# A change to a kernel

A Trainium2 kernel in raw Bass. Each change is traced through the code before it is run; then its result is given, and at the end why.

## The inputs

From the reference program:

~~~python
kernel_name = 'mk_sandwich_d1_jaxref_r4_c83c6a'
~~~

The reference program's inputs, by name, type and shape:

~~~text
L0_attn_x: float32 [1, 4096, 512]
L0_attn_A_log: float32 [512, 16]
L0_attn_D_skip: float32 [512]
L0_attn_W_x: float32 [512, 96]
L0_attn_W_dt: float32 [64, 512]
L0_attn_b_dt: float32 [512]
L0_ffn_gate_w: float32 [512, 8]
L0_ffn_w1: float32 [8, 512, 2048]
L0_ffn_b1: float32 [8, 2048]
L0_ffn_w2: float32 [8, 2048, 512]
L0_ffn_b2: float32 [8, 512]
L0_ffn_wd: float32 [8, 512, 32]
L0_ffn_wu: float32 [8, 32, 512]
L0_ffn_sw1: float32 [512, 2048]
L0_ffn_sb1: float32 [2048]
L0_ffn_sw2: float32 [2048, 512]
L0_ffn_sb2: float32 [512]
L0_ffn_swd: float32 [512, 32]
L0_ffn_swu: float32 [32, 512]
~~~

## The kernel

This version passes the check below. Parts that the changes do not touch are left out, as marked.

~~~python
from contextlib import ExitStack
import concourse.bass as bass
from concourse import mybir
F32 = mybir.dt.float32
F32R = mybir.dt.float32r
I32 = mybir.dt.int32
ALU = mybir.AluOpType
ACT = mybir.ActivationFunctionType
AXX = mybir.AxisListType.X
P = 128
T, D = 4096, 512
NS, RANK = 16, 64
DT = D // P
CH = 512
CT = CH // P
NCH = T // CH
NT = T // P
E, K = 8, 2
CAP = int(T * 1.25 / E)
SLOTS = K * CAP
FF, LR = 4 * D, 32
FC = FF // P
# ... lines 23 to 26 left out
def after(eng, sem, value):
    if isinstance(value, int) and value <= 0:
        return
    eng.wait_ge(sem, value)
# ... lines 31 to 33 left out
def prepare(nc, sem, const, early, x, A_log, D_skip, W_x, W_dt, b_dt, dt_d, dtx_d, bc_d, xT_d):
    ident, A_neg, eps, Dg = const["ident"], const["A_neg"], const["eps"], const["Dg"]
    NX = RANK + 2 * NS
    XR = 3
    with ExitStack() as ctx:
        def sb(name, shape, dt=F32):
            return ctx.enter_context(nc.sbuf_tensor(name, shape, dt))
# ... lines 41 to 46 left out
        half = sb("a_minus_half", [P, CT])
# ... lines 48 to 51 left out
        u, w1, low, lg = (sb(n, [P, DT, CH]) for n in ("a_u", "a_w1", "a_low", "a_lg"))
        dt, dx = ring("a_dt", 2, [P, DT, CH]), ring("a_dx", 2, [P, DT, CH])
        psT = [ctx.enter_context(nc.psum_tensor(f"a_psT{q}", [P, CH], F32)) for q in range(2)]
        psX = ctx.enter_context(nc.psum_tensor("a_psX", [P, CH], F32))
        psZ = ctx.enter_context(nc.psum_tensor("a_psZ", [P, DT, CH], F32))
# ... lines 57 to 65 left out
        s_az, s_u, s_w1, s_lg, s_low, s_r, s_dt, s_dx = (
# ... lines 67 to 70 left out
        def steps(lead, lag):
            return range(-lead, NCH + lag)
        @block.sync
        def _(sp):
# ... lines 75 to 122 left out
        def _(pool):
# ... lines 124 to 142 left out
        def _(act):
# ... lines 144 to 190 left out
        def _(dve):
# ... lines 192 to 239 left out
        def _(pe):
            def turn(c):
                pe.wait_ge(s_xn, (c + 1) * CT)
                for d in range(DT):
                    after(pe, s_xnT, c * DT + d - 1)
                    for t in range(CT):
                        last = nc.tensor.transpose(psT[d % 2][:, t * P:(t + 1) * P],
                                                   xn[c % XR][:, t, d * P:(d + 1) * P], ident[:, :])
                    last.then_inc(s_xT, 1)
            def step_size(c):
                pe.wait_ge(s_xpT, c + 1)
                after(pe, s_r, c)
                for d in range(DT):
                    last = nc.tensor.matmul(psZ[:, d, :], wdt[:, d * P:(d + 1) * P], xpT[c % 2][:, :],
                                            start=True, stop=True)
                last.then_inc(s_z, 1)
            def project(c):
                after(pe, s_xpT, c)
                for d in range(DT):
                    pe.wait_ge(s_xnT, c * DT + d + 1)
                    last = nc.tensor.matmul(psX[0:NX, :], wx[:, d, :], xnT[c % XR][:, d, :],
                                            start=(d == 0), stop=(d == DT - 1))
                last.then_inc(s_xp, 1)
# ... lines 263 to 283 left out
NU = NS * DT
U_RING, PR_RING = 6, 5
U_LEAD = 5
J = FC + 1
BT = 4
FB = T // (BT * P) - 1
# ... lines 290 to 306 left out
def mix(nc, sem, const, early, x, dt_d, dtx_d, bc_d, xT_d, w, ws_d, lgT_d, x1_d, xt_d, sh_d):
    ident, A_neg, mv1, Dg = const["ident"], const["A_neg"], const["mv_x1"], const["Dg"]
# ... lines 309 to 311 left out
    with ExitStack() as ctx:
        def sb(name, shape, dt=F32):
            return ctx.enter_context(nc.sbuf_tensor(name, shape, dt))
# ... lines 315 to 329 left out
        carry, b1T = few[:, 0:NU], few[:, NU:NU + FC]
# ... lines 331 to 333 left out
        sd, rstd, nmr, sd2, rstd2, nmr2, half = (
            few[:, NU + FC + (14 + i) * CT:NU + FC + (15 + i) * CT] for i in range(7))
        psA = [ctx.enter_context(nc.psum_tensor(f"b_psA{q}", [P, CH], F32)) for q in range(2)]
        psY = ctx.enter_context(nc.psum_tensor("b_psY", [P, CT, P], F32))
        psH = ctx.enter_context(nc.psum_tensor("b_psH", [P, CH], F32))
        psS = [ctx.enter_context(nc.psum_tensor(f"b_psS{t}", [P, D], F32)) for t in range(BT)]
        s_c0, s_half = sem("b_carry_zero"), sem("b_minus_half")
        s_dA, s_u, s_h, s_cd, s_pd, s_y, s_yc = (
            sem(f"b_{n}") for n in ("dA", "u", "h", "carry", "hC", "y_added", "pass_added"))
        s_ys, s_st, s_mv, s_sd, s_rs, s_nm, s_yn, s_st2, s_mv1, s_sd2, s_rs2, s_nm2 = (
# ... lines 344 to 349 stand in the diff
        s_xn, s_T, s_xhi, s_xlo = (sem(f"b_{n}") for n in ("x_normed", "x_turned", "x_hi", "x_lo"))
        s_xt = [sem(f"b_xt_stored{q}") for q in range(2)]
        s_w1 = [sem(f"b_w1_loaded{k}") for k in range(W1_RING)]
        s_w2 = [sem(f"b_w2_loaded{k}") for k in range(W2_RING)]
        s_mm1, s_ev, s_g, s_h0a, s_h0, s_hh, s_hl, s_mm2, s_yev = (
# ... lines 355 to 361 left out
        s_whs, s_wls = ([sem(f"b_w_{n}_stored{q}") for q in range(2)] for n in ("hi", "lo"))
# ... lines 363 to 391 left out
        def _(sp):
# ... lines 393 to 482 left out
        def _(act):
# ... lines 484 to 554 left out
            def split_hi(i):
# ... lines 556 to 558 left out
                nc.scalar.copy(halves(hh, i), raw_pair(i)).then_inc(s_wh, 1)
            def static_hi():
                act.wait_ge(s_stat, 5 * 16)
                nc.scalar.copy(L1h[:, :, 0:L3].rearrange("p a (g n) -> p a g n", g=3),
                               wd_raw.unsqueeze(2).to_broadcast([P, DT, 3, LR])).then_inc(s_lhi, 1)
                nc.scalar.copy(L1h[:, :, L3:L3 + E], gate_raw).then_inc(s_lhi, 1)
                nc.scalar.copy(L2[:, :], wu_raw).then_inc(s_lhi, 1)
            for g in range(END):
# ... lines 567 to 571 left out
                if g == NU:
                    act.wait_ge(s_bias, 32)
                    nc.scalar.mul(b2bc[:, :], b2bc[:, :], SHARE).then_inc(s_b02, 1)
# ... lines 575 to 602 left out
        def _(dve):
            nc.vector.memset(carry[:, :], 0.0).then_inc(s_c0, 1)
            dve.wait_ge(s_c0, 1)
            def recur(g):
# ... lines 607 to 611 left out
                nc.vector.tensor_tensor_scan(psA[q][:, :], psA[q][:, :], u[g % U_RING][:, :],
                                             carry[:, k:k + 1], ALU.mult, ALU.add).then_inc(s_h, 1)
# ... lines 614 to 634 left out
            def x_lo(b, t):
                dve.wait_ge(s_xhi, b * BT + t + 1)
                cols = slice(t * P, (t + 1) * P)
                nc.vector.tensor_tensor(Xl[:, :, cols], psH[:, :].rearrange("p (a b) -> p a b", a=DT),
                                        Xh[:, :, cols].bitcast(F32), ALU.subtract).then_inc(s_xlo, 1)
            def low_rank_lo(b):
                dve.wait_ge(s_h0a, b + 1)
                third = slice(2 * LR, L3)
# ... lines 643 to 649 stand in the diff
                    dve.wait_ge(s_T, min(b + 2, FB + 1) * BT)
                    dve.wait_ge(s_xt[t - 2], min(b + 2, FB + 1) * (BT // 2) * 16)
                nc.vector.scalar_tensor_tensor(yst[t][:, :], psS[t][:, :], SHARE, b2bc[:, :], ALU.mult, ALU.add)\
                    .then_inc(s_yev, 1)
            def static_lo():
                dve.wait_ge(s_stat, 5 * 16)
                dve.wait_ge(s_lhi, 3)
                nc.vector.tensor_tensor(L1l[:, :, 0:L3].rearrange("p a (g n) -> p a g n", g=3),
                                        wd_raw.unsqueeze(2).to_broadcast([P, DT, 3, LR]),
                                        L1h[:, :, 0:L3].rearrange("p a (g n) -> p a g n", g=3).bitcast(F32),
                                        ALU.subtract).then_inc(s_llo, 1)
                nc.vector.tensor_tensor(L1l[:, :, L3:L3 + E], gate_raw, L1h[:, :, L3:L3 + E].bitcast(F32),
                                        ALU.subtract).then_inc(s_llo, 1)
                nc.vector.tensor_tensor(L2[LR:2 * LR, :], wu_raw[LR:2 * LR, :], L2[LR:2 * LR, :].bitcast(F32),
                                        ALU.subtract).then_inc(s_l2, 1)
# ... lines 665 to 690 left out
        def _(pool):
# ... lines 692 to 700 left out
            def h_lo(b, j):
# ... lines 702 to 706 left out
                nc.gpsimd.tensor_tensor(hl[:, o, :], hb[:, k, :], hh[:, o, :].bitcast(F32),
                                        ALU.subtract).then_inc(s_hl, 1)
            def inverse(c):
# ... lines 710 to 712 left out
                nc.gpsimd.tensor_scalar(nmr[:, :], mv[:, :, 0], -1.0, None, ALU.mult).then_inc(s_neg, 1)
                pool.wait_ge(s_sd, c + 1)
                nc.gpsimd.tensor_tensor(rstd[:, :], sd[:, :], half[:, :], ALU.pow).then_inc(s_rs, 1)
                pool.wait_ge(s_neg, c + 1)
                pool.wait_ge(s_rs, c + 1)
                nc.gpsimd.tensor_tensor(nmr[:, :], nmr[:, :], rstd[:, :], ALU.mult).then_inc(s_nm, 1)
# ... lines 719 to 723 left out
            def inverse_x1(b):
# ... lines 725 to 728 left out
                nc.gpsimd.tensor_scalar(nmr2[:, :], mv1[:, rows, 0], -1.0, None, ALU.mult).then_inc(s_neg2, 1)
                pool.wait_ge(s_sd2, b + 1)
                nc.gpsimd.tensor_tensor(rstd2[:, :], sd2[:, :], half[:, :], ALU.pow).then_inc(s_rs2, 1)
                pool.wait_ge(s_neg2, b + 1)
                pool.wait_ge(s_rs2, b + 1)
                nc.gpsimd.tensor_tensor(nmr2[:, :], nmr2[:, :], rstd2[:, :], ALU.mult).then_inc(s_nm2, 1)
# ... lines 735 to 759 left out
            def load_first():
# ... lines 761 to 763 left out
                for part, a in enumerate(const["weights"]["W1"]):
                    nc.gpsimd.dma_start(a[:, 0:AHEAD, :, :].rearrange("p j a f -> p j (a f)"),
                                        ws_d[0:AHEAD, :, part, :].rearrange("j p x -> p j x")).then_inc(s_first, 16)
            nc.gpsimd.memset(half[:, :], -0.5).then_inc(s_half, 1)
# ... lines 768 to 796 left out
        def _(pe):
            def add(g):
# ... lines 799 to 802 left out
                for t in range(CT):
                    last = nc.tensor.matmul(psY[:, t, :], pr[g % PR_RING][:, t * P:(t + 1) * P], ident[:, :],
                                            start=(n == 0 and t == 0), stop=False, is_transpose=True,
                                            skip_group_check=True)
                last.then_inc(s_y, 1)
            def add_skip(s):
                pe.wait_ge(s_sk, (s + 1) * 16)
                for t in range(CT):
                    last = nc.tensor.matmul(psY[:, t, :], sk[:, t * P:(t + 1) * P], Dg[:, s % DT, :],
                                            start=False, stop=True, skip_group_check=True)
                last.then_inc(s_yc, 1)
            def turn(b, t):
# ... lines 815 to 819 left out
                for d in range(DT):
                    last = nc.tensor.transpose(psH[:, d * P:(d + 1) * P], xn[t % 2][:, d * P:(d + 1) * P], ident[:, :])
                last.then_inc(s_T, 1)
            def up(b, j):
# ... lines 824 to 834 left out
                for d in range(DT):
                    for i, (a, v) in enumerate(((wh, Xh), (wh, Xl), (wl, Xh))):
                        last = nc.tensor.matmul(out, a[:, d, :], v[:, d, :],
                                                start=(d == 0 and i == 0), stop=(d == DT - 1 and i == 2))
                last.then_inc(s_mm1, 1)
            def down(b, j):
                if j == 0:
                    after(pe, s_yev, b * BT)
                    pe.wait_ge(s_h0, b + 1)
                    for t in range(BT):
                        last = nc.tensor.matmul(psS[t][:, :], hh0[:, t * P:(t + 1) * P], L2[:, :], start=True, stop=False)
                else:
# ... lines 847 to 849 left out
                    w2h, w2l = w2[n % W2_RING][:, 0, :], w2[n % W2_RING][:, 1, :]
                    for t in range(BT):
                        cols = slice(t * P, (t + 1) * P)
# ... lines 853 to 859 stand in the diff
                    if g % NS == NS - 1:
                        add_skip(g // NS)
# ... lines 862 to 873 left out
SB = T // (BT * P)
ST = SLOTS // P
# ... lines 876 to 879 left out
RING = 4
FRONT, FRONT_0 = (2, 6, 10, 14), (15, 16)
BATCH = 8
BATCHES = K * NT // BATCH
BATCH_AT = (6, 7, 8, 9, 10, 11, 12, 12)
PICKED = 4 + 6 * K
TRAIL = 2
REST_AT = (1, 3)
# ... lines 888 to 899 left out
def expert_weights(nc):
    spent, whole = ExitStack(), ExitStack()
    def sb(name, shape, dt, where):
        return where.enter_context(nc.sbuf_tensor(name, shape, dt))
# ... lines 904 to 911 left out
def experts(nc, sem, const, w, ws_d, lgT_d, x1_d, xt_d, acc_d, w_d, out_d):
    ident, eps, mv1 = const["ident"], const["eps"], const["mv_x1"]
    wgt = const["wgt"]
    with ExitStack() as ctx:
        def sb(name, shape, dt=F32, where=ctx):
            return where.enter_context(nc.sbuf_tensor(name, shape, dt))
# ... lines 918 to 931 left out
        raw = [sb(f"raw{q}", [P, 512]) for q in range(RING)]
# ... lines 933 to 938 left out
        RB = sb("RB", [P, K, NT, E], F32, rt)
        U, ones = sb("U", [P, P], F32, rt), sb("ones", [P, P], F32, rt)
        lg = sb("lg", [P, NT, E], F32, rt)
        m8, r8, w8 = sb("m8", [P, NT], F32, rt), sb("r8", [P, NT], F32, rt), sb("w8", [P, E], F32, rt)
        mx, pos = sb("mx", [P, K, NT], F32, rt), sb("pos", [P, K, NT], F32, rt)
        tok, tok_f = sb("tok", [P, NT], I32, rt), sb("tok_f", [P, NT], F32, rt)
# ... lines 945 to 947 left out
        high1 = sb("high_one_hot", [P, 2, BATCH, E * ST], F32R, rt)
        count_i = RA[:, :, :, :].rearrange("p k t e -> p (k t e)").bitcast(I32)[:, 0:P]
        weight_rows = ones[0:K * NT, :]
        late = RB[:, 1, :, :].rearrange("p t e -> p (t e)").bitcast(I32)
# ... lines 952 to 964 left out
        b1T, b1e = biases[:, 0:(E + 1) * FC], biases[:, (E + 1) * FC:(E + 2) * FC]
# ... lines 966 to 972 left out
        half = mv1[:, 0, :]
# ... lines 974 to 978 left out
        psH = [ctx.enter_context(nc.psum_tensor(f"c_psH{q}", [P, 512], F32)) for q in range(2)]
        psT = [ctx.enter_context(nc.psum_tensor(f"c_psT{q}", [P, DT, P], F32)) for q in range(2)]
        psY = [ctx.enter_context(nc.psum_tensor(f"c_psY{t}", [P, D], F32)) for t in range(BT)]
# ... lines 982 to 987 left out
        s_spare, s_slots, s_sidx, s_share = (
            sem(f"c_{n}") for n in ("spare_rows", "slot_rows", "scatter_rows", "share"))
        s_whi, s_wlo = sem("c_weights_hi"), sem("c_weights_lo")
        s_bin, s_bt, s_b1, s_b2 = (sem(f"c_{n}") for n in ("b1_in", "b1_turned", "b1", "b2"))
        s_T, s_xhi, s_xlo = (sem(f"c_{n}") for n in ("turned", "x_hi", "x_lo"))
        s_mm1, s_gelu, s_hhi, s_hlo, s_mm2, s_yev = (
            sem(f"c_{n}") for n in ("hidden", "gelu", "h_hi", "h_lo", "mm2", "y_out"))
        s_lin, s_lT, s_lg = (sem(f"c_{n}") for n in ("logits_in", "logits_turned", "logits"))
        s_rc, s_v, s_ex, s_cum, s_rows, s_low, s_high, s_add, s_idx = (
            sem(f"c_{n}") for n in ("router_consts", "router_step", "router_exp", "cumulated",
                                    "rows", "low_one_hot", "high_one_hot", "slots_added", "expert_slots"))
        s_heq = sem("c_high_equal")
        s_cf, s_st = sem("c_counts"), sem("c_slot_tokens")
        s_b1e = sem("c_b1_expert")
        g_sp, g_pool, g_pe, g_act, g_dve = (sem(f"c_gate_{n}") for n in ("sp", "pool", "pe", "act", "dve"))
# ... lines 1003 to 1013 left out
        def unit(g=None, m=None):
            i = g if m is None else PAIRS + m
            return i, TG2 if m is None else 1
        def tiles_before(i):
            return i * TG2 if i <= PAIRS else PAIRS * TG2 + i - PAIRS
        def last_y(m):
            return yst[Y_TILE[1][m]] if m < BT else sums_of[m]
        def logits_in(b):
            a = (OH if b < 4 else RB)[:, :, :, :].rearrange("p k t e -> p (k t e)")
            return a[b % 4 * 32:b % 4 * 32 + E, :]
        def shared(b):
            return dict(B=0, t0=0, n=BT, gathered=False, k=2)
        def expert(e, k):
            o, n = EB[k]
            return dict(B=e * 3 + 1 + k, t0=e * ST + BT + o, x0=e * ST + o, n=n, gathered=True, e=e, k=k)
        X_OF = (2, 0, 1)
        def piece(wset, w_):
            W1, W2, WD, WU = wset
            r = raw[w_ % RING]
            if w_ < 2:
                a = slice(2 * w_, 2 * w_ + 2)
                v = r[:, 0:2 * LR].rearrange("p (a n) -> p a n", a=2)
                hi, lo = (m[:, a, 0:L3].rearrange("p a (g n) -> p a g n", g=3) for m in (L1h, L1l))
                return (WD.rearrange("(a p) n -> p a n", p=P)[:, a, :], v, hi, lo,
                        v.unsqueeze(2).to_broadcast([P, 2, 3, LR]))
            if w_ < 4:
                a = slice((w_ - 2) * 256, (w_ - 1) * 256)
                return WU[:, a], r[0:L3, 0:256], L2[:, a], L2[0:LR, a], r[0:L3, 0:256]
            j = (w_ - 4) // 2
            if w_ % 2 == 0:
                v = r[:, :].rearrange("p (a n) -> p a n", a=DT)
                return (W1.rearrange("(a p) f -> p a f", p=P)[:, :, j * P:(j + 1) * P], v,
                        W1h[:, j, :, :], W1l[:, j, :, :], v)
            return W2[j * P:(j + 1) * P, :], r[:, :], W2h[:, j, :], W2l[:, j, :], r[:, :]
        def group_of(j):
            return [j in k for k in GROUPS].index(True)
        def pieces_of(j):
            return range(0, 4) if j == 0 else range(2 + 2 * j, 4 + 2 * j)
        def weights_of(e):
            def at(a):
                return a[bass.ds(e, 1), :, :].rearrange("o r c -> (o r) c")
            return at(w["w1"]), at(w["w2"]), at(w["wd"]), at(w["wu"])
        def first_piece(s):
            return (s - 1) * PIECES
        def first_round(s):
            return (s - 1) * (PIECES // RING)
        SHARED_W = (w["sw1"], w["sw2"], w["swd"], w["swu"])
# ... lines 1061 to 1068 left out
        def step_after(k, pair, row):
            steps = {}
# ... lines 1071 to 1079 left out
        def _(sp):
            def load_chunk(s, wset, j):
                for w_ in pieces_of(j):
                    pass_gate(sp, s_wlo, first_piece(s) + w_ - RING + 1, g_sp)
                    src, view = piece(wset, w_)[:2]
                    if w_ in (2, 3):
                        for g in range(2):
                            sp.dma_start(view[g * LR:(g + 1) * LR, :], src).then_inc(s_raw[w_ % RING], 16)
                        view = view[2 * LR:L3, :]
                    sp.dma_start(view, src).then_inc(s_raw[w_ % RING], 16)
            def load_pieces(s, wset):
                for j in range(J):
                    load_chunk(s, wset, j)
            def bias2(e, at):
                pass_gate(sp, s_b2w, at["t0"], g_sp)
                sp.dma_start(b2bc[:, :], w["b2"][bass.ds(e, 1), :].rearrange("o d -> (o d)").partition_broadcast(P))\
                    .then_inc(s_b2, 16)
            sp.dma_start(raw[0][:, 0:P], w["b1"].rearrange("e (c p) -> (e c) p", p=P)).then_inc(s_bin, 16)
            sp.dma_start(raw[1][0:FC, 0:P], w["sb1"].rearrange("(c p) -> c p", p=P)).then_inc(s_bin, 16)
            for b in range(SB):
                sp.dma_start(logits_in(b), lgT_d[:, b * BT * P:(b + 1) * BT * P]).then_inc(s_lin, 16)
            sp.dma_start(b2bc[:, :], w["sb2"].partition_broadcast(P)).then_inc(s_b2, 16)
            sp.wait_ge(s_bt, 2)
            load_pieces(1, weights_of(0))
            bias2(0, expert(0, 0))
            for e in range(1, E):
                load_pieces(e + 1, weights_of(e))
                bias2(e, expert(e, 0))
            def load_pair(g):
# ... lines 1109 to 1116 left out
            sp.wait_ge(s_wlo, first_piece(E) + PIECES)
            sp.wait_ge(s_mm1, (expert(E - 1, 0)["B"] + 1) * J)
# ... lines 1119 to 1122 left out
            for g in range(PAIRS):
# ... lines 1124 to 1127 left out
                if g == 5:
                    sp.wait_ge(s_mm1, (expert(E - 1, 1)["B"] + 1) * J)
# ... lines 1130 to 1135 left out
        def _(act):
            def convert(s, w_, used=None):
                _, _, hi, _, view = piece(SHARED_W, w_)
                act.wait_ge(s_raw[w_ % RING],
                            (first_round(s) + w_ // RING + 1 + 2 * s * (w_ % RING > 1)) * 16)
                if used is not None:
                    act.wait_ge(s_mm2, used)
                nc.scalar.copy(hi, view).then_inc(s_whi, 1)
# ... lines 1144 to 1146 left out
            def x_hi(at, xb, used, t):
                act.wait_ge(s_T, at["x0"] + t + 1)
                if used is not None:
                    after(act, s_mm1, used)
                nc.scalar.copy(X[xb][0][:, :, t * P:(t + 1) * P], psT[t % 2][:, :, :]).then_inc(s_xhi, 1)
            def weigh_bias(at, t):
# ... lines 1153 to 1162 left out
                nc.scalar.mul(out, b2bc[:, :], scale).then_inc(s_b2w, 1)
# ... lines 1164 to 1175 left out
            def run(at, b1, nxt=None, wset=None, rest=None, extra=None, weigh=True, front=FRONT):
                G, n = at["B"] * J, at["n"]
                for j in range(J):
                    act.wait_ge(s_mm1, G + j + 1)
                    after(act, s_hlo, G + j)
                    if j == 0:
                        nc.scalar.activation(h32[0:L3, 0:n * P], psH[0][0:L3, 0:n * P], ACT.Gelu).then_inc(s_gelu, 1)
                    else:
                        nc.scalar.activation(h32[:, 0:n * P], psH[j % 2][:, 0:n * P], ACT.Gelu,
# ... lines 1185 to 1199 stand in the diff
            nc.scalar.copy(b1T[:, 0:E * FC], psT[0][:, 0, 0:E * FC]).then_inc(s_b1, 1)
            act.wait_ge(s_bt, 2)
            nc.scalar.copy(b1T[:, E * FC:], psT[1][:, 0, 0:FC]).then_inc(s_b1, 1)
            act.wait_ge(s_b1, 2)
            def exponentials():
                act.wait_ge(s_v, 2)
                nc.scalar.activation(lg[:, :, :], lg[:, :, :], ACT.Exp).then_inc(s_ex, 1)
            def store_weights():
                act.wait_ge(s_wT, 1)
                nc.scalar.copy(weight_rows, psT[1][0:K * NT, 0, :]).then_inc(s_wTc, 1)
                act.wait_ge(s_wTc, 1)
# ... lines 1211 to 1217 stand in the diff
                pass_gate(act, s_gelu, expert(e, 0)["B"] * J, g_act)
                nc.scalar.copy(b1e[:, :], b1T[:, bass.ds(e * FC, FC)]).then_inc(s_b1e, 1)
                act.wait_ge(s_b1e, e + 1)
                run(expert(e, 0), b1e, nxt=nxt(e, 1), rest=(e + 1, expert(e - 1, 2) if e else shared(SB - 1)))
                run(expert(e, 1), b1e, nxt=nxt(e, 2), extra=step_after(1, norm_pair, norm_rows) if last else None)
                if last:
                    run(expert(e, 2), b1e, extra=step_after(2, norm_pair, norm_rows), weigh=False)
                else:
                    run(expert(e, 2), b1e, nxt=nxt(e + 1, 0), wset=e + 2)
            for e in range(E - 1):
                expert_blocks(e)
            expert_blocks(E - 1, last=True)
            nc.scalar.activation(sd[:, 0, 1:2], eps, ACT.Sqrt)
            for m in range(BT, LASTS):
                i, _ = unit(m=m)
                act.wait_ge(d_mv, tiles_before(i) + 1)
                nc.scalar.activation(sd[:, i % 4, 0:1], mv[:, i % 4, 0:1, 1], ACT.Sqrt, bias=eps).then_inc(d_sd, 1)
# ... lines 1235 to 1247 stand in the diff
                nc.gpsimd.indirect_dma_start(
                    out=xrow[t % 2][:, :], out_offset=None, in_=xt_d[:, :],
                    in_offset=bass.IndirectOffsetOnAxis(ap=idx[:, EB[k][0] + t:EB[k][0] + t + 1], axis=0),
# ... lines 1251 to 1270 left out
            def scatter(e, k):
                at = expert(e, k)
# ... lines 1273 to 1284 left out
            def load_shared(k):
                a, n = GROUPS[k][0] - 1, len(GROUPS[k])
                for part, (m1, m2) in enumerate(((W1h, W2h), (W1l, W2l))):
                    if k >= AHEAD:
                        nc.gpsimd.dma_start(m1[:, a:a + n, :, :].rearrange("p j a f -> p j (a f)"),
                                            ws_d[a:a + n, :, part, :].rearrange("j p x -> p j x")).then_inc(s_pre[k], 16)
# ... lines 1291 to 1299 left out
            nc.gpsimd.iota(tok[:, :], [[P, NT]], base=1, channel_multiplier=1).then_inc(s_rc, 1)
# ... lines 1301 to 1306 left out
            nc.gpsimd.tensor_copy(tok_f[:, :], tok[:, :]).then_inc(s_cf, 1)
            nc.gpsimd.tensor_copy(count_f[:, :], count_i).then_inc(s_cf, 1)
            nc.gpsimd.affine_select(out=U[:, :], in_=U[:, :], compare_op=ALU.is_gt, fill=0.0,
                                    base=0, pattern=[[1, P]], channel_multiplier=-1).then_inc(s_rc, 1)
# ... lines 1311 to 1328 stand in the diff
                gathers(e, 2, range(2))
                scatter(e, 0)
                gathers(e, 2, range(2, 4))
                gather_weights(e, 2)
                slots_known(e + 1)
# ... lines 1334 to 1345 stand in the diff
                q = i % 4
                pool.wait_ge(d_mv, tiles_before(i) + n)
                after(pool, d_n, tiles_before(i - 3) if i >= 4 else 0)
                nc.gpsimd.tensor_scalar(sd[:, q, 0:n], mv[:, q, 0:n, 1], EPS, None, ALU.add).then_inc(d_sd, 1)
                nc.gpsimd.tensor_scalar(nm[:, q, 0:n], mv[:, q, 0:n, 0], -1.0, None, ALU.mult).then_inc(d_neg, 1)
                pool.wait_ge(d_sd, i + 1)
                nc.gpsimd.tensor_tensor(rs[:, q, 0:n], sd[:, q, 0:n], half[:, 0:n], ALU.pow).then_inc(d_rs, 1)
                pool.wait_ge(d_neg, i + 1)
                pool.wait_ge(d_rs, i + 1)
                nc.gpsimd.tensor_tensor(nm[:, q, 0:n], nm[:, q, 0:n], rs[:, q, 0:n], ALU.mult).then_inc(d_nm, 1)
            def gather_last(m):
                col = EB[1][0] + m
                pool.wait_ge(s_mm1, expert(E - 1, 2)["B"] * J + m + 2)
# ... lines 1359 to 1376 left out
            nc.gpsimd.memset(half[:, :], -0.5).then_inc(d_half, 1)
# ... lines 1378 to 1397 left out
        def _(dve):
            def x_lo(at, xb, t):
                dve.wait_ge(s_xhi, at["x0"] + t + 1)
                cols = slice(t * P, (t + 1) * P)
                nc.vector.tensor_tensor(X[xb][1][:, :, cols], psT[t % 2][:, :, :], X[xb][0][:, :, cols].bitcast(F32),
                                        ALU.subtract).then_inc(s_xlo, 1)
            def leave(at, t):
                dve.wait_ge(s_mm2, (at["B"] + 1) * J)
# ... lines 1406 to 1412 stand in the diff
                    after(dve, s_mm2, G + j - 1 if j >= 2 else G)
                    dve.wait_ge(s_gelu, G + j + 1)
                    if j == 0:
                        two, third = ((slice(*r), a[1]) for r in ((0, 2 * LR), (2 * LR, L3)))
                        nc.vector.tensor_copy(hh[0][two], h32[two])
                        nc.vector.tensor_copy(hl[0][third], h32[third]).then_inc(s_hhi, 1)
                        dve.wait_ge(s_hhi, G + 1)
                        nc.vector.tensor_tensor(hh[0][third], h32[third], hl[0][third].bitcast(F32), ALU.subtract)\
                            .then_inc(s_hlo, 1)
                    else:
                        nc.vector.tensor_copy(hh[j % 2][a], h32[a]).then_inc(s_hhi, 1)
                        dve.wait_ge(s_hhi, G + j + 1)
                        nc.vector.tensor_tensor(hl[j % 2][a], h32[a], hh[j % 2][a].bitcast(F32), ALU.subtract)\
                            .then_inc(s_hlo, 1)
                    if late is not None and j == 0:
                        for t in (2, 3):
                            leave(late, t)
                    if nxt and j - 1 in front and front.index(j - 1) < nxt[0]["n"]:
                        x_lo(*nxt, front.index(j - 1))
# ... lines 1432 to 1437 stand in the diff
                    for t in range(2):
                        leave(at, t)
# ... lines 1440 to 1444 left out
            def over_e(a):
                return a.unsqueeze(2).to_broadcast([P, NT, E])
# ... lines 1447 to 1453 stand in the diff
            def probabilities():
                dve.wait_ge(s_ex, 1)
                step(v.tensor_reduce(m8[:, :], lg[:, :, :], AXX, ALU.add))
                step(v.reciprocal(r8[:, :], m8[:, :]))
                step(v.tensor_tensor(lg[:, :, :], lg[:, :, :], over_e(r8[:, :]), ALU.mult))
            def pick(k):
                step(v.tensor_reduce(wgt[:, k, :], lg[:, :, :], AXX, ALU.max))
                step(v.tensor_tensor(RB[:, k, :, :], lg[:, :, :], over_e(wgt[:, k, :]), ALU.is_equal))
                step(v.tensor_tensor(RB[:, k, :, :], RB[:, k, :, :], w8b, ALU.mult))
                step(v.tensor_reduce(mx[:, k, :], RB[:, k, :, :], AXX, ALU.max))
            def mark(k):
                step(v.tensor_tensor(OH[:, k, :, :], RB[:, k, :, :], over_e(mx[:, k, :]), ALU.is_equal))
                if k + 1 < K:
                    step(v.scalar_tensor_tensor(lg[:, :, :], OH[:, k, :, :], -2.0, lg[:, :, :], ALU.mult, ALU.add))
                else:
                    assert count[0] == PICKED
# ... lines 1470 to 1500 left out
            def expert_slots(e):
# ... lines 1502 to 1504 left out
                v.tensor_copy(idx[:, :], slot_g[:, bass.ds(e * ST, ST)]).then_inc(s_idx, 1)
            def scatter_rows(e):
                for i in range(4):
                    pass_gate(dve, s_yst[i], added(e, i), g_dve)
                v.tensor_copy(sidx[:, :], slot_s[:, bass.ds(e * ST, ST)]).then_inc(s_sidx, 1)
            def one_hots(i):
                k, r = i * BATCH // NT, slice(i * BATCH % NT, i * BATCH % NT + BATCH)
                low, high = low1[:, i % 2, :, :], high1[:, i % 2, :, :]
                def spread(a, n):
                    return a.unsqueeze(2).to_broadcast([P, BATCH, n])
                def counts(n):
                    return count_f[:, 0:n].unsqueeze(1).to_broadcast([P, BATCH, n])
                dve.wait_ge(s_rows, 1)
# ... lines 1518 to 1525 stand in the diff
                dve.wait_ge(s_st, 1)
                v.tensor_scalar(slot_g[:, :], slot_s[:, :], -1.0, 0.0, ALU.add, ALU.max).then_inc(s_st, 1)
# ... lines 1528 to 1531 left out
                dve.wait_ge(s_slots, 1)
                v.scalar_tensor_tensor(spare[:, :], slot_s[:, :], 0.0, spare[:, :], ALU.is_equal, ALU.mult).then_inc(s_slots, 1)
# ... lines 1534 to 1550 stand in the diff
                for t in range(n):
                    v.bn_stats(st[:, i % 2, t, :], tile_of(t)).then_inc(d_st, 1)
                for t in range(n):
# ... lines 1554 to 1584 left out
            def leave_rows(m):
                dve.wait_ge(d_done, m - BT + 1)
                dve.wait_ge(d_fill, m + 1)
                v.scalar_tensor_tensor(sums_of[m][:, :], psY[m - BT][:, :], scale_of(m), sums_of[m][:, :],
                                       ALU.mult, ALU.add).then_inc(d_fill, 1)
                dve.wait_ge(d_fill, LASTS + m - BT + 1)
            def scale_rows(m):
                i, _ = unit(m=m)
# ... lines 1593 to 1598 left out
            def steps_of(k):
                steps = step_after(k, add_pair, add_rows)
                for g, (at_k, j) in enumerate(PAIR_AT):
                    if at_k == k:
                        steps.setdefault(j, []).append(lambda g=g: stats_pair(g))
                if k == 2:
                    for m, j in enumerate(ROW_AT):
                        steps.setdefault(j, []).append(lambda m=m: sum_rows(m))
                    for o, j in enumerate(FILL_AT):
# ... lines 1608 to 1619 stand in the diff
            run(expert(e, 2), late=expert(e, 1), extra=steps_of(2), leaves=False)
            for m in range(BT, LASTS + 2):
                if m < LASTS:
# ... lines 1623 to 1629 left out
        def _(pe):
            def turn(at, t):
                pe.wait_ge(s_xg[t % 2], (at["x0"] // 2 + t // 2 + 1) * 16)
                after(pe, s_xlo, at["x0"] + t - 1)
                for d in range(DT):
                    last = nc.tensor.transpose(psT[t % 2][:, d, :], xrow[t % 2][:, d * P:(d + 1) * P], ident[:, :])
                last.then_inc(s_T, 1)
            def products(out, pairs):
                n = 3 * len(pairs)
                i = 0
                for (ah, al), (bh, bl) in pairs:
                    for a, b in ((ah, bh), (ah, bl), (al, bh)):
                        last = nc.tensor.matmul(out, a, b, start=(i == 0), stop=(i == n - 1))
                        i += 1
                return last
            def run(at, xb, s, lead=None, nxt=None, extra=None, final=False, front=FRONT):
# ... lines 1646 to 1648 left out
                def up(j):
# ... lines 1650 to 1652 left out
                    else:
                        pe.wait_ge(s_wlo, first_piece(s) + (4 if j == 0 else 4 + 2 * j))
                    after(pe, s_gelu, G + j - 1 if j >= 2 else G)
                    if j == 0:
                        if at["gathered"]:
                            pe.wait_ge(s_xlo, at["x0"] + n)
                        wh, wl = L1h, L1l
                    else:
                        wh, wl = W1h[:, j - 1, :, :], W1l[:, j - 1, :, :]
                    out = psH[j % 2][0:L3 + E if j == 0 else P, cols]
# ... lines 1663 to 1671 stand in the diff
                    for t in range(n):
                        c = slice(t * P, (t + 1) * P)
                        if j == 0:
                            if at["gathered"]:
                                pe.wait_ge(s_yev, at["t0"] - (2 if at["k"] == 1 else 4) + min(t, 1 if at["k"] == 1 else 3) + 1)
                            last = nc.tensor.matmul(psY[t][:, :], hh[0][0:L3, c], L2[:, :], start=True, stop=False)
                            continue
                        wh, wl = W2h[:, j - 1, :], W2l[:, j - 1, :]
                        for i, (a, b) in enumerate(((hh, wh), (hh, wl), (hl, wh))):
                            last = nc.tensor.matmul(psY[t][:, :], a[j % 2][:, c], b,
                                                    start=False, stop=(j == J - 1 and i == 2))
                        if final and j == J - 1 and t < n - 1:
                            last.then_inc(d_done, 1)
                    last.then_inc(d_done if final and j == J - 1 else s_mm2, 1)
# ... lines 1686 to 1688 left out
                for j in range(J):
                    if j + 1 < J:
                        up(j + 1)
                    if nxt and j in front and front.index(j) < nxt["n"]:
                        t = front.index(j)
                        turn(nxt, t)
                    if extra and j in extra:
                        for part in extra[j]:
                            part()
                    down(j)
            def turn_biases():
# ... lines 1700 to 1711 stand in the diff
                pe.wait_ge(s_v, PICKED)
                pe.wait_ge(s_rc, 7 + E)
                pe.wait_ge(s_b1, 2)
                picked = OH[:, :, :, :].rearrange(flat)
                nc.tensor.matmul(psT[0][:, :, :].rearrange("p a b -> p (a b)"), U[:, :], picked, start=True, stop=True)
                nc.tensor.matmul(psT[1][:, :, :].rearrange("p a b -> p (a b)"), ones[:, :], picked,
                                 start=True, stop=True).then_inc(s_cum, 1)
            def turn_weights():
                pe.wait_ge(s_rows, 1)
                nc.tensor.transpose(psT[1][0:K * NT, 0, :], wgt[:, :, :].rearrange("p k t -> p (k t)"), ident[:, :])\
                    .then_inc(s_wT, 1)
            def add_slots(i):
                pe.wait_ge(s_low, i + 1)
                pe.wait_ge(s_high, i + 1)
                for o in range(BATCH):
                    last = nc.tensor.matmul(psT[0][:, 0, 0:E * ST], low1[:, i % 2, o, :], high1[:, i % 2, o, :],
                                            start=(i == 0 and o == 0), stop=(i == BATCHES - 1 and o == BATCH - 1))
                last.then_inc(s_add, 1)
            steps = {0: [turn_logits], 3: [cumulate], 6: [turn_weights], FRONT_0[0] - 1: [lambda: pe.wait_ge(s_wTc, 1)]}
# ... lines 1731 to 1744 left out
def program(nc, a, out):
    with ExitStack() as ctx:
        def sem(name):
            return ctx.enter_context(nc.semaphore(name))
# ... lines 1749 to 1755 left out
        const = {n: ctx.enter_context(nc.sbuf_tensor(n, s, d)) for n, s, d in (
            ("ident", [P, P], F32), ("eps_row", [P, LINE], F32), ("mv_x1", [P, NT, 2], F32))}
        const["eps"] = const["eps_row"][:, 0:1]
        const["wgt"] = ctx.enter_context(nc.sbuf_tensor("wgt", [P, K, NT], F32))
        const["A_neg"] = const["wgt"][:, :, :].rearrange("p k t -> p (k t)").rearrange("p (a n) -> p a n", a=DT)
        const["weights"] = expert_weights(nc)
        with ExitStack() as scans:
            def tile(name, shape):
                return scans.enter_context(nc.sbuf_tensor(name, shape, F32))
# ... lines 1765 to 1770 left out
            def sem_kept(name):
                kept.append(nc.alloc_semaphore(name=name))
                return kept[-1]
            def sem_of_phase(name):
                own.append(nc.alloc_semaphore(name=name))
# ... lines 1776 to 1784 left out
            def kept_tile(name, shape, dt=F32R, where=ctx):
                return where.enter_context(nc.sbuf_tensor(name, shape, dt, side="right"))
# ... lines 1787 to 1814 left out
~~~

## The check

Each version is built for the chip and then run in the instruction-level simulator with its race detector on. The run must end, and the outputs must be finite and agree with the reference within bounds. A version can fail by a data race, a semaphore race, a deadlock, NaN or inf, wrong values, a read of memory that it has not written, or a refusal by the build. The simulator fills memory that was never written with NaN and refuses most reads of bytes that still belong to an earlier tile. The race detector takes semaphore waits and drains, with what follows from them, as order. Queue order serves between TensorE's matmuls and transposes, except in the row-tile case below; on another engine it does not order a compute instruction's write after an earlier compute instruction's read, whatever the distance. It also counts as data races, when nothing orders them, two engines on one PSUM bank and 32-partition quadrant, reads included; two matmuls from different row tiles of one tiling mode into one bank and quadrant; and two Pool instructions in which different Q7 cores both read or both write the same 16 partitions, the cores being counted from each operand's start partition. A wait on an engine's compute instruction covers its earlier compute instructions. Most reads of SBUF or PSUM bytes last written under another tensor's name are refused, padding included.

## Change 1, to the kernel above

~~~diff
--- before.py
+++ after.py
@@ -344,6 +344,7 @@
             sem(f"b_{n}") for n in ("y_out", "stats", "meanvar", "var_eps", "rstd", "nmr", "normed", "stats2",
                                     "meanvar_x1", "var_eps2", "rstd2", "nmr2"))
         s_x1 = [sem(f"b_x1_{q}") for q in range(2)]
+        s_tile = sem("b_last_tiles")
         s_first = sem("b_first_weights_in")
         s_neg, s_neg2 = sem("b_minus_mean"), sem("b_minus_mean2")
         s_out = sem("b_x1_stored")
@@ -643,7 +644,10 @@
                 nc.vector.tensor_tensor(hh0[third, :], g0[third, :], hh0[third, :].bitcast(F32), ALU.subtract)\
                     .then_inc(s_h0, 1)
             def shared_out(b, t):
-                dve.wait_ge(s_mm2, (b + 1) * J)
+                if b < FB - 1:
+                    dve.wait_ge(s_mm2, (b + 1) * J)
+                else:
+                    dve.wait_ge(s_tile, t + 1)
                 dve.wait_ge(s_b02, 1)
                 after(dve, s_sh[t], b * 16)
                 if t >= 2:
@@ -853,7 +857,9 @@
                         hi, lo = hh[:, n % HH_RING, cols], hl[:, n % HH_RING, cols]
                         for i, (a, v) in enumerate(((hi, w2h), (hi, w2l), (lo, w2h))):
                             last = nc.tensor.matmul(psS[t][:, :], a, v, start=False, stop=(j == FC and i == 2))
-                last.then_inc(s_mm2, 1)
+                        if b == FB - 1 and j == FC and t < BT - 1:
+                            last.then_inc(s_tile, 1)
+                last.then_inc(s_tile if b == FB - 1 and j == FC else s_mm2, 1)
             for g in range(END):
                 if g < UNITS:
                     add(g)
@@ -1185,15 +1191,15 @@
                                              bias=b1[:, j - 1:j]).then_inc(s_gelu, 1)
                     if nxt and j - 1 in front and front.index(j - 1) < nxt[0]["n"]:
                         x_hi(*nxt, front.index(j - 1))
-                    if extra and j in extra:
-                        for part in extra[j]:
-                            part()
                     if weigh and j in WEIGH_AT and WEIGH_AT.index(j) < n:
                         weigh_bias(at, WEIGH_AT.index(j))
                     if wset is not None and j >= TRAIL:
                         convert_chunk(wset, j - TRAIL, at)
                     if rest is not None and j in REST_AT:
                         convert_chunk(rest[0], J - TRAIL + REST_AT.index(j), rest[1])
+                    if extra and j in extra:
+                        for part in extra[j]:
+                            part()
                 if nxt and J - 1 in front:
                     x_hi(*nxt, front.index(J - 1))
             act.wait_ge(s_bt, 1)
@@ -1211,7 +1217,17 @@
                 for k in range(K):
                     act.dma_start(w_d[k].rearrange("(r p) o -> r (p o)", p=P), weight_rows[k * NT:(k + 1) * NT, :])\
                         .then_inc(s_wst, 16)
-            run(shared(SB - 1), b1T[:, E * FC:], nxt=(expert(0, 0), X_OF[0], None), front=FRONT_0, wset=1, extra={1: (exponentials,), 8: (store_weights,)})
+            def weigh_one_hots(i):
+                act.wait_ge(s_heq, i + 1)
+                for o in range(BATCH):
+                    t = i * BATCH % NT + o
+                    high = high1[:, i % 2, o, :]
+                    last = nc.scalar.mul(high, high.bitcast(F32), tok_f[:, t:t + 1])
+                last.then_inc(s_high, 1)
+            steps = {1: [exponentials], 7: [store_weights]}
+            for i, j in enumerate(BATCH_AT):
+                steps.setdefault(j, []).append(lambda i=i: weigh_one_hots(i))
+            run(shared(SB - 1), b1T[:, E * FC:], nxt=(expert(0, 0), X_OF[0], None), front=FRONT_0, wset=1, extra=steps)
             def expert_blocks(e, last=False):
                 def nxt(e_, k):
                     return (expert(e_, k), X_OF[k], (expert(e_, k)["B"] - 2) * J + 1)
@@ -1235,13 +1251,6 @@
                 norm_rows(m)
         @block.gpsimd
         def _(pool):
-            def lows(s, j):
-                for w_ in pieces_of(j):
-                    _, _, hi, lo, view = piece(SHARED_W, w_)
-                    if w_ in (2, 3):
-                        hi, view = lo, view[0:LR, :]
-                    pool.wait_ge(s_whi, first_piece(s) + w_ + 1)
-                    nc.gpsimd.tensor_tensor(lo, view, hi.bitcast(F32), ALU.subtract).then_inc(s_wlo, 1)
             def gather(e, k, t):
                 at = expert(e, k)
                 pass_gate(pool, s_T, at["x0"] + t - 1, g_pool)
@@ -1311,18 +1320,12 @@
             nc.gpsimd.memset(fresh.rearrange("p (x t) -> p x t", t=NT)[:, :, 0:1], 0.0).then_inc(s_rc, 1)
             for k in range(2, len(GROUPS)):
                 load_shared(k)
-            for j in range(J - 6):
-                lows(1, j)
             slots_known(0)
             gathers(0, 0, range(2))
             pool.wait_ge(s_wst, K * 16)
             gather_weights(0, 0)
-            for j in range(J - 6, J - TRAIL):
-                lows(1, j)
             gathers(0, 1, range(2))
             store_shared(SB - 1)
-            for j in range(J - TRAIL, J):
-                lows(1, j)
             gathers(0, 1, range(2, 4))
             gather_weights(0, 1)
             def steady(e):
@@ -1334,12 +1337,8 @@
                 gathers(e + 1, 0, range(2))
                 gather_weights(e + 1, 0)
                 scatter(e, 1)
-                for j in range(J - TRAIL):
-                    lows(e + 2, j)
                 gathers(e + 1, 1, range(2))
                 scatter(e, 2)
-                for j in range(J - TRAIL, J):
-                    lows(e + 2, j)
                 gathers(e + 1, 1, range(2, 4))
                 gather_weights(e + 1, 1)
             def inverse(i, n):
@@ -1406,7 +1405,14 @@
                 dve.wait_ge(s_b2w, at["t0"] + t + 1)
                 out, scale = y_out(at, t)
                 nc.vector.scalar_tensor_tensor(out, psY[t][:, :], scale, out, ALU.mult, ALU.add).then_inc(s_yev, 1)
-            def run(at, nxt=None, extra=None, late=None, leaves=True, front=FRONT):
+            def lows(s, j):
+                for w_ in pieces_of(j):
+                    _, _, hi, lo, view = piece(SHARED_W, w_)
+                    if w_ in (2, 3):
+                        hi, view = lo, view[0:LR, :]
+                    dve.wait_ge(s_whi, first_piece(s) + w_ + 1)
+                    nc.vector.tensor_tensor(lo, view, hi.bitcast(F32), ALU.subtract).then_inc(s_wlo, 1)
+            def run(at, nxt=None, wset=None, rest=None, extra=None, late=None, leaves=True, front=FRONT):
                 G, n = at["B"] * J, at["n"]
                 for j in range(J):
                     a = (slice(0, P), slice(0, n * P))
@@ -1432,6 +1438,10 @@
                     if extra and j in extra:
                         for part in extra[j]:
                             part()
+                    if wset is not None and j >= TRAIL:
+                        lows(wset, j - TRAIL)
+                    if rest is not None and j in REST_AT:
+                        lows(rest, J - TRAIL + REST_AT.index(j))
                 if nxt and J - 1 in front:
                     x_lo(*nxt, front.index(J - 1))
                 if leaves:
@@ -1447,7 +1457,7 @@
             v = nc.vector
             w8b = w8[:, :].unsqueeze(1).to_broadcast([P, NT, E])
             def less_max():
-                dve.wait_ge(s_lg, 4)
+                dve.wait_ge(s_lg, 1)
                 dve.wait_ge(s_rc, 7 + E)
                 step(v.tensor_reduce(m8[:, :], lg[:, :, :], AXX, ALU.max))
                 step(v.tensor_tensor(lg[:, :, :], lg[:, :, :], over_e(m8[:, :]), ALU.subtract))
@@ -1518,8 +1528,6 @@
                 after(dve, s_add, i - 1)
                 v.tensor_tensor(high, counts(E * ST), spread(hl_f[:, 0, k, r], E * ST), ALU.is_equal).then_inc(s_heq, 1)
                 v.tensor_tensor(low, counts(P), spread(hl_f[:, 1, k, r], P), ALU.is_equal).then_inc(s_low, 1)
-                dve.wait_ge(s_heq, i + 1)
-                v.tensor_tensor(high, high.bitcast(F32), spread(tok_f[:, r], E * ST), ALU.mult).then_inc(s_high, 1)
             def find_slots():
                 dve.wait_ge(s_add, BATCHES)
                 v.tensor_copy(slot_s[:, :], psT[0][:, 0, 0:E * ST]).then_inc(s_st, 1)
@@ -1534,17 +1542,16 @@
                 dve.wait_ge(s_slots, 2)
                 v.scalar_tensor_tensor(slot_s[:, :], slot_s[:, :], -1.0, spare[:, :], ALU.add, ALU.add).then_inc(s_slots, 1)
                 dve.wait_ge(s_slots, 3)
-            dve.wait_ge(s_lT, 1)
-            for q in range(4):
-                nc.vector.tensor_copy(lg[:, :, :].rearrange("p (i q t) e -> p q i (t e)", q=4, t=BT)[:, q, :, :],
-                                      psY[q][:, 0:SB // 4 * BT * E].rearrange("p (i x) -> p i x", i=SB // 4))\
-                    .then_inc(s_lg, 1)
-            routing = {0: [less_max], 1: [probabilities, lambda: pick(0), lambda: mark(0)],
+            def logits():
+                dve.wait_ge(s_lT, 1)
+                v.tensor_copy(lg[:, :, :].rearrange("p t e -> p (t e)"),
+                              psT[1][:, :, :].rearrange("p a b -> p (a b)")[:, P:P + NT * E]).then_inc(s_lg, 1)
+            routing = {0: [logits, less_max], 1: [probabilities, lambda: pick(0), lambda: mark(0)],
                        2: [lambda: pick(1), lambda: mark(1)], 3: [totals, sums], 4: [places], 5: [table_rows]}
             for i, j in enumerate(BATCH_AT):
                 routing.setdefault(j, []).append(lambda i=i: one_hots(i))
             routing[BATCH_AT[-1] + 1] = [find_slots]
-            run(shared(SB - 1), nxt=(expert(0, 0), X_OF[0]), front=FRONT_0, extra=routing)
+            run(shared(SB - 1), nxt=(expert(0, 0), X_OF[0]), front=FRONT_0, wset=1, extra=routing)
             def stats(i, n, tile_of):
                 q = i % 4
                 after(dve, d_nm, i - 3)
@@ -1608,12 +1615,13 @@
                         steps.setdefault(j, []).append(lambda o=o: fill_rows(BT + o))
                 return steps
             def first_block(e):
-                run(expert(e, 0), late=expert(e - 1, 2), nxt=(expert(e, 1), X_OF[1]), extra={12: (lambda: scatter_rows(e),)})
+                run(expert(e, 0), late=expert(e - 1, 2), nxt=(expert(e, 1), X_OF[1]), rest=e + 1,
+                    extra={12: (lambda: scatter_rows(e),)})
             for e in range(E - 1):
                 first_block(e)
                 run(expert(e, 1), nxt=(expert(e, 2), X_OF[2]))
                 expert_slots(e + 1)
-                run(expert(e, 2), late=expert(e, 1), nxt=(expert(e + 1, 0), X_OF[0]))
+                run(expert(e, 2), late=expert(e, 1), nxt=(expert(e + 1, 0), X_OF[0]), wset=e + 2)
             e = E - 1
             first_block(e)
             run(expert(e, 1), nxt=(expert(e, 2), X_OF[2]), extra=steps_of(1))
@@ -1663,9 +1671,6 @@
                     products(out, [((wh[:, d, :], wl[:, d, :]), (Xh[:, d, cols], Xl[:, d, cols]))
                                    for d in range(DT)]).then_inc(s_mm1, 1)
                 def down(j):
-                    if j == 0:
-                        if lead:
-                            pe.wait_ge(s_lg, 4)
                     pe.wait_ge(s_hlo, G + j + 1)
                     if s == 0 and 0 < j <= AHEAD:
                         pe.wait_ge(s_pre[group_of(j)], 32)
@@ -1700,12 +1705,13 @@
                 pe.wait_ge(s_bin, 32)
                 nc.tensor.transpose(psT[0][:, 0, :], raw[0][:, 0:P], ident[:, :]).then_inc(s_bt, 1)
                 nc.tensor.transpose(psT[1][:, 0, 0:FC], raw[1][0:FC, 0:P], ident[0:FC, 0:FC]).then_inc(s_bt, 1)
+            logits_out = psT[1][:, :, :].rearrange("p a b -> p (a b)")
             def turn_logits():
                 pe.wait_ge(s_lin, SB * 16)
                 for t in range(NT):
                     b = t // BT
-                    k, o = b % 4 * 32, (b // 4 * BT + t % BT) * E
-                    last = nc.tensor.transpose(psY[b % 4][:, o:o + E], logits_in(b)[:, t % BT * P:(t % BT + 1) * P],
+                    k, o = b % 4 * 32, P + t * E
+                    last = nc.tensor.transpose(logits_out[:, o:o + E], logits_in(b)[:, t % BT * P:(t % BT + 1) * P],
                                                ident[k:k + E, k:k + E])
                 last.then_inc(s_lT, 1)
             def cumulate():
~~~

### Trace

1. Hunks in order.
- `mix` gains the semaphore `s_tile`.
- `shared_out` waits on `s_tile >= t + 1` for block `FB - 1`.
- `down` in `mix` raises `s_tile` once per token tile at `j == FC` of that block, in place of the last `s_mm2`.
- ACT `run` in `experts` moves `extra` behind weighing and conversion.
- ACT gains `weigh_one_hots`, and `store_weights` moves from step 8 to 7.
- Pool loses `lows` and all its calls. DVE gains `lows`, with `wset` and `rest` arguments.
- `less_max` waits `s_lg >= 1`. `one_hots` loses its multiply.
- Logits are copied once, from `psT[1]` columns 128 on, instead of from four `psY` banks.
- PE `down` loses its `s_lg` wait, and `turn_logits` writes `psT[1]` instead of `psY[b % 4]`.

2. `s_tile`. T/(4·128) = 8, so FB = 7 and the special block is b = 6. For t = 0, 1, 2 the increment sits after the three products of tile t at j = 16. The final `last.then_inc` gives the fourth, for t = 3. DVE waits 1, 2, 3, 4, and all increments come from TensorE in order, whose matmuls complete in order. Each psS[t] is its own bank, so DVE reading psS[0] while PE writes psS[1] is legal. `s_mm2` now ends at 7·17 − 1 = 118. No printed wait in `mix` asks for 119, though some ring waits are left out.

3. ACT order. `exponentials` at j = 1 waits `s_v >= 2`, which DVE gives in `less_max` at its step 0. That needs `s_lT` from PE at its step 0, behind `up(1)`. PE's `up(1)` has G = 0 and needs no gelu. ACT at j = 1 therefore waits only on steps already reachable. `store_weights` at 7 needs `s_wT`, which PE raises at step 6 after `s_rows`, given by DVE in step 5. No cycle appears.

4. One-hot weighing. DVE raises `s_heq` to i + 1 after the comparison. ACT waits for it, scales eight slices of high1[:, i % 2] in place by `tok_f[:, t:t+1]`, and the last raises `s_high`. PE waits `s_high >= i + 1`. For i = 0, t runs 0..7; for i = 3, 24..31; for i = 4, t starts at 0 again, for k = 1. That matches the old `tok_f[:, r]`. Reuse of the slot at i = 2 has `after(dve, s_add, 1)`, and PE's add had waited for `s_high`, so the ACT accesses are ordered before DVE's overwrite. ScalarE accepts a [P,1] scale and an SBUF output. Is `tok_f` written before ACT reads it? Pool writes it with `s_cf`; the DVE waits for its counts are in lines left out, and the chain through `s_heq` probably covers it.

5. `lows` on DVE. At j = 2, ACT converts chunk 0 (pieces 0..3) and DVE waits `s_whi` 1..4 before each subtract. SP's piece w needs `s_wlo >= first_piece + w − 3`. For chunk j' the last piece is 3 + 2j', requiring 2j' lows, which end with chunk j' − 2. ACT at step j thus depends on DVE's step j − 2. At j = 12, ACT converts first and then weighs, while DVE makes the one-hots first and then waits `s_whi`: ACT's conversion precedes its `s_heq` wait, so both proceed. The chunks 15 and 16 go at REST_AT 1 and 3 of the next block on both engines: `rest=e + 1` in `first_block`, which matches ACT's `rest=(e + 1, ...)`. Counts are kept.

6. Logit copy. `psT[1]` is [P, 4, 128] fp32, 2 KiB, one bank. Logits take columns 128 + 8t, up to 128 + 256 = 384, inside it. The order t·8 + e matches lg's "p (t e)". Dropping the psY wait in `down(0)` is consistent, since psY no longer holds logits.

7. Which PE tiles write there? `logits_in(b)` is `a[b % 4 * 32:b % 4 * 32 + E, :]`, so the moving operand starts at partition 0 for b = 0, 32 for b = 1, 64 for b = 2 and 96 for b = 3, with K = 8 and `ident[k:k + E, k:k + E]` at the same partitions. The Trainium skill on TensorE states that the row tile follows the start partition of the operands: t = 0..3 are in row tile 0, t = 4..7 in row tile 32, t = 12..15 in 96, and t = 16 back in 0.

8. Where do they write? Before, `psY[b % 4]` gave every row tile its own bank. Now `logits_out[:, o:o + E]` is `psT[1]` for all 32, on all 128 output partitions, thus all four quadrants of one bank. At t = 3 the write goes to columns 152..159 from row tile 0; at t = 4 to 160..167 from row tile 32. Between them the loop has no wait: the only wait is `pe.wait_ge(s_lin, SB * 16)` before it, and only the last transpose raises `s_lT`. Could queue order serve? The Trainium skill on PSUM says two TensorE writes from different row tiles of one mode into one bank and quadrant raise a collision, and the check exempts exactly this pair from queue order. The columns being disjoint does not help. The pair t = 3, t = 4 is an unordered conflict in any schedule.

9. A second look at `psT[1]`: ACT reads `psT[1][:, 0, 0:FC]` into b1T and raises `s_b1` to 2. The printed `turn_logits` waits only for `s_lin`, and `s_b1 >= 2` is awaited first in `cumulate`, step 3. SP raises `s_lin` independently of ACT, and `up(1)` waits for no gelu at G = 0. So PE may write the bank ACT reads, unless an omitted line at the start of PE `run` waits. This one is possible; step 8 does not depend on it.

10. Weighing: steps 2 to 6 leave no hang and no wrong count. The four row tiles put into one PSUM bank by `turn_logits` are certain on every run and met in the first block of `experts`; the ACT read of the same bank ranks second and is the same kind. The forecast is a data race.

Verdict before the run: it fails with a data race (chance of passing: 4 in 100).

### Result

The version failed with a data race.

~~~text
PsumBankConflict: PSUM bank conflict (core 0): PE WRITE(c_psT1) and the earlier PE WRITE(c_psT1) both use PSUM bank 3, partitions 0-31, and nothing orders them: the earlier instruction is PE instruction #5338 and engine PE is only synchronized with PE instructions through #5308. PSUM collision: two Tensor Engine matmuls from different row tiles (stationary operands at SBUF partitions 0 and 32, tiling mode 32x128) write the same PSUM bank quadrant (partitions 0-127 and 0-127) without ordering. The PE array runs different row tiles of one tiling mode concurrently; on trn2 this is NRT error 1004 (PSUM_COLLISION) at 4 or more fp32 columns per matmul and silently wrong sums at 1-2 columns.
Prior Instruction I-26579 :  PE Matmult out=[dt.float32@c_psT1_set+152:[[512, 128], [1, 8]]] in=[dt.float32@ident_set:[[128, 8], [1, 8]], dt.float32@OH_set+384:[[512, 8], [1, 128]]] start_tensor_calc=True stop_tensor_calc=True is_transpose=True tile_size=(32, 128) tile_position=(0, 0) 
Current Instruction I-26580 :  PE Matmult out=[dt.float32@c_psT1_set+160:[[512, 128], [1, 8]]] in=[dt.float32@ident_set+4128:[[128, 8], [1, 8]], dt.float32@OH_set+16384:[[512, 8], [1, 128]]] start_tensor_calc=True stop_tensor_calc=True is_transpose=True tile_size=(32, 128) tile_position=(32, 0) 
~~~

## Trying a fix

Steps 7 and 8 found this: instructions 26579 and 26580 are t = 3 and t = 4, at `c_psT1` columns 152 and 160, from row tiles 0 and 32. A repair that keeps all 32 transposes in `psT[1]` must order each change of row tile. The bank read of step 9 is the same slip at another place and needs `s_b1` at 2 first.

~~~diff
--- before.py
+++ after.py
@@ -1544,5 +1544,5 @@
                 dve.wait_ge(s_slots, 3)
             def logits():
-                dve.wait_ge(s_lT, 1)
+                dve.wait_ge(s_lT, 4)
                 v.tensor_copy(lg[:, :, :].rearrange("p t e -> p (t e)"),
                               psT[1][:, :, :].rearrange("p a b -> p (a b)")[:, P:P + NT * E]).then_inc(s_lg, 1)
@@ -1709,10 +1709,13 @@
             def turn_logits():
                 pe.wait_ge(s_lin, SB * 16)
-                for t in range(NT):
-                    b = t // BT
-                    k, o = b % 4 * 32, P + t * E
-                    last = nc.tensor.transpose(logits_out[:, o:o + E], logits_in(b)[:, t % BT * P:(t % BT + 1) * P],
-                                               ident[k:k + E, k:k + E])
-                last.then_inc(s_lT, 1)
+                pe.wait_ge(s_b1, 2)
+                for q in range(4):
+                    after(pe, s_lT, q)
+                    for b in range(q, SB, 4):
+                        for t in range(BT):
+                            k, o = q * 32, P + (b * BT + t) * E
+                            last = nc.tensor.transpose(logits_out[:, o:o + E], logits_in(b)[:, t * P:(t + 1) * P],
+                                                       ident[k:k + E, k:k + E])
+                    last.then_inc(s_lT, 1)
             def cumulate():
                 pe.wait_ge(s_v, PICKED)
~~~

The 32 transposes run in four groups of eight, one row tile each, and a wait on the previous group's completion stands at every change. Columns stay `P + t * E`, so the single copy still fits `lg`. `s_lT` now ends at 4, the count DVE awaits; a left-out wait on it would be a risk. ACT makes both bias copies before its `run`, so the `s_b1` wait should close no cycle. A fault hidden elsewhere in the change weighs most. Chance of passing: 78 in 100.

The patched version passed the check.

The run confirms that ordering the row tiles ends the conflict in `psT[1]`; on a chip the patched version was not run. The patch cures the fault and keeps the single copy into `lg`. The `s_b1` wait was not tested alone. The text before the patch calls step 9's read "the same slip": it is a PE write against an ACT read, not two row tiles, and whether left-out lines already ordered it is unknown.

## Why change 1 failed

The check and the Trainium skill on PSUM decide the case: TensorE writes from different row tiles of one tiling mode may not share a bank and quadrant without an order between them. The passing kernel met this with `psY[b % 4]`, which gave each row tile its own bank.

A chip would be harmed: the message gives error 1004 at four or more fp32 columns per matmul, and each transpose here writes 8.

The trace in hindsight. The forecast was right, and step 8 decided it.

Step 7 is false in "the moving operand starts at partition 0 for b = 0": the output is 128 partitions by 8 columns, so `logits_in` is the stationary operand [8, 128] and the `ident` slice [8, 8] moves. The partitions and row tiles it gives are correct.

Step 5 is false for chunk 1 in "which end with chunk j' − 2": its last piece, 5, needs the lows of pieces 0 and 1, which belong to chunk 0. ACT at step 3 therefore depends on DVE's step 2, which still closes no cycle.

Step 4 leaned on left-out waits for `tok_f` ("probably covers it"), and steps 2 and 9 also met left-out lines. Step 9's ACT read against PE writes is not settled by the message. In the patched version `pe.wait_ge(s_b1, 2)` orders both bias copies before the logit transposes, whatever the left-out lines hold.

To carry over. When transposes or matmuls of one tiling mode whose inputs start in different row tiles are gathered into one PSUM bank, list the row tile, bank and output quadrants of each write. Where the row tile changes and the writes share a quadrant, look for a wait or a drain that orders them; disjoint columns and TensorE queue order do not protect them.
